# A change to a kernel

A Trainium2 kernel in Tile for eight cores. Each change is traced through the code before it is run; then its result is given, and at the end why.

## The inputs

From the reference program:

~~~python
kernel_name = 'mk_conv_seq_d1_conv_nchw256_4e88a3'
~~~

The reference program's inputs, by name, type and shape, before any split over the cores:

~~~text
x: bfloat16 [32, 256, 80, 80]
L0_conv_w1: bfloat16 [128, 256]
L0_conv_bn1_g: bfloat16 [128]
L0_conv_bn1_b: bfloat16 [128]
L0_conv_bn1_m: bfloat16 [128]
L0_conv_bn1_v: bfloat16 [128]
L0_conv_router_w: bfloat16 [4, 128]
L0_conv_router_b: bfloat16 [4]
L0_conv_ew: bfloat16 [4, 128, 128, 3, 3]
L0_conv_ebn_g: bfloat16 [4, 128]
L0_conv_ebn_b: bfloat16 [4, 128]
L0_conv_ebn_m: bfloat16 [4, 128]
L0_conv_ebn_v: bfloat16 [4, 128]
L0_conv_w3: bfloat16 [256, 128]
L0_conv_bn3_g: bfloat16 [256]
L0_conv_bn3_b: bfloat16 [256]
L0_conv_bn3_m: bfloat16 [256]
L0_conv_bn3_v: bfloat16 [256]
~~~

## The kernel

This version passes the check below.

~~~python
from concourse import bass, mybir
from concourse.libnrt import PhysicalAddress, get_dma_mask_from_physical, logical_to_physical_core_id
from concourse.masks import make_identity
BF = mybir.dt.bfloat16
F32 = mybir.dt.float32
ALU = mybir.AluOpType
ACTF = mybir.ActivationFunctionType
AX = mybir.AxisListType
NB = 4
T = 800
H2 = 400
TT = 100
NT = T // TT
NX = 10
ND = 6
NR = 12
UNITS = 33
AL = 2
E = 4
EPS = 0.001
P0 = "L0_conv_"
def input_shard_spec():
    return {}
def _pa(logical):
    return PhysicalAddress.from_phys(logical_to_physical_core_id(logical, 0))
def kernel(tc, ins, outs):
    nc = tc.nc
    out = outs[0]
    POOL = mybir.EngineType.Pool
    pid = nc.partition_id()
    is0 = pid == 0
    not0 = pid != 0
    oo = out[:].rearrange("b (h c) y x -> b c h (y x)", h=2)
    xx = ins["x"][:].rearrange("b (h c) y x -> b c h (y x)", h=2)
    with (
        tc.sbuf_pool(name="const", bufs=1) as cp,
        tc.sbuf_pool(name="slots", bufs=1) as sp,
        tc.sbuf_pool(name="xin", bufs=3) as xp,
        tc.sbuf_pool(name="work", bufs=2) as wp,
        tc.sbuf_pool(name="yes", bufs=5) as yp,
        tc.sbuf_pool(name="fin", bufs=3) as fp,
        tc.sbuf_pool(name="route", bufs=2) as rp,
        tc.psum_pool(name="mm", bufs=4) as pp,
    ):
        x0 = [sp.tile([128, 2 * H2], BF, name=f"x0{i}") for i in range(2)]
        xring = [sp.tile([128, 2 * T], BF, name=f"xr{i}") for i in range(NX)]
        slots = [sp.tile([128, 8, 2 * T], BF, name=f"slot{i}") for i in range(NB)]
        ident = cp.tile([128, 128], BF, name="ident")
        pls, xgs, xis, parts, wds, yes, prs, pos, sos, fins = {}, {}, {}, {}, {}, {}, {}, {}, {}, {}
        def place(u, r):
            return (0, r * T + u * H2, H2) if u < 2 else (u - 1, r * T, T)
        def ntok(u):
            return H2 if u < 2 else T
        def xtile(u):
            return x0[u][:] if u < 2 else xring[u % NX][:]
        def hv(ap, n):
            return ap[:, :2 * n].rearrange("p (h t) -> p h t", h=2)
        def jv(ap, n):
            return ap[:, :n].rearrange("p (j t) -> p j t", t=H2)
        def conv(u):
            n = ntok(u)
            nj = n // H2
            xt = hv(xtile(u), n)
            ps = pp.tile([128, 2, 512], F32, name="ps", tag="mm")
            for k in range(2):
                for j in range(nj):
                    nc.tensor.matmul(ps[:, j, :H2], lhsT=w1T[:, k, :], rhs=xt[:, k, j * H2:(j + 1) * H2], start=(k == 0), stop=(k == 1))
            xis[u] = xi = fp.tile([128, T], BF, name="xi")
            nc.scalar.activation(out=jv(xi, n), in_=ps[:, :nj, :H2], func=ACTF.Silu, scale=sc[:, 0:1], bias=sh[:, 0:1])
        def route_l(u):
            xi = xis[u]
            nt = ntok(u) // TT
            pl = pp.tile([128, NT, E], F32, name="pl", tag="mm")
            for t in range(nt):
                nc.tensor.matmul(pl[:TT, t, :], lhsT=xi[:, t * TT:(t + 1) * TT], rhs=rwT[:], start=True, stop=True)
            def small(name, *shape):
                return rp.tile([128, NT, *shape], F32, name=name)[:TT, :nt]
            L = small("L", E)
            if u > 1:
                nc.vector.tensor_tensor(out=L, in0=pl[:TT, :nt], in1=rbt[:TT, :nt], op=ALU.add)
            else:
                pls[u] = pl
            parts[u] = L, small("rank", E), small("mask", E), small("ml", E), rp.tile([128, NT], F32, name="s2")[:TT, :nt], small("d", E), small("gt", E, E), small("eq", E, E)
        def add_bias(u):
            nt = ntok(u) // TT
            nc.vector.tensor_tensor(out=parts[u][0], in0=pls[u][:TT, :nt], in1=rbt[:TT, :nt], op=ALU.add)
        def route_steps(u):
            L, rank, mask, ml, s2, d, gt, eq = parts[u]
            nt = ntok(u) // TT
            v = nc.vector
            lj = L.unsqueeze(2).to_broadcast([TT, nt, E, E])
            le = L.unsqueeze(3).to_broadcast([TT, nt, E, E])
            return [
                lambda: v.tensor_tensor(out=eq, in0=lj, in1=le, op=ALU.is_equal),
                lambda: v.tensor_tensor(out=gt, in0=lj, in1=le, op=ALU.is_gt),
                lambda: v.tensor_tensor(out=eq, in0=eq, in1=tri[:TT, :nt], op=ALU.mult),
                lambda: v.tensor_tensor(out=gt, in0=gt, in1=eq, op=ALU.add),
                lambda: v.tensor_reduce(out=rank, in_=gt, axis=AX.X, op=ALU.add),
                lambda: v.tensor_scalar(out=mask, in0=rank, scalar1=1.5, scalar2=None, op0=ALU.is_lt),
                lambda: v.tensor_tensor(out=ml, in0=mask, in1=L, op=ALU.mult),
                lambda: v.tensor_reduce(out=s2, in_=ml, axis=AX.X, op=ALU.add),
                lambda: v.scalar_tensor_tensor(out=d, in0=s2.unsqueeze(2).to_broadcast([TT, nt, E]), scalar=-0.5, in1=L, op0=ALU.mult, op1=ALU.add),
            ]
        def run(steps):
            for f in steps:
                f()
        def route_t(u):
            L, rank, mask, ml, s2, d, gt, eq = parts[u]
            nt = ntok(u) // TT
            nc.scalar.activation(out=d, in_=d, func=ACTF.Tanh)
            wds[u] = wd = rp.tile([128, NT, E], BF, name="wd")
            nc.vector.scalar_tensor_tensor(out=wd[:TT, :nt], in0=d, scalar=1.0, in1=mask, op0=ALU.add, op1=ALU.mult)
        def expert(u, e):
            xi, n = xis[u], ntok(u)
            nj = n // H2
            pe_ = pp.tile([128, 2, 512], F32, name="pe_", tag="mm")
            for j in range(nj):
                nc.tensor.matmul(pe_[:, j, :H2], lhsT=ewT[:, e, :], rhs=xi[:, j * H2:(j + 1) * H2], start=True, stop=True)
            yes[u, e] = ye = yp.tile([128, T], BF, name="ye")
            nc.scalar.activation(out=jv(ye, n), in_=pe_[:, :nj, :H2], func=ACTF.Silu, scale=sc[:, 1 + e:2 + e], bias=sh[:, 1 + e:2 + e])
        def weigh(u, e):
            if e == 0:
                prs[u] = wp.tile([128, E, T], BF, name="pr")
            wd, ye, pr, n = wds[u], yes[u, e], prs[u], ntok(u)
            pb = pp.tile([128, 2, 512], F32, name="pb", tag="mm")
            for t in range(n // TT):
                j, q = divmod(t, NT // 2)
                nc.tensor.matmul(pb[:, j, q * TT:(q + 1) * TT], lhsT=wd[:TT, t, e:e + 1].to_broadcast([TT, 128]), rhs=ident[:TT, :TT], start=True, stop=True)
            nc.vector.tensor_tensor(out=jv(pr[:, e, :], n), in0=pb[:, :n // H2, :H2], in1=jv(ye, n), op=ALU.mult)
            if e == 1 and u > 1:
                nc.vector.tensor_tensor(out=pr[:, 0, :n], in0=pr[:, 0, :n], in1=pr[:, 1, :n], op=ALU.add)
        def proj(u, e, halves=(0, 1)):
            if e == 1 and u > 1:
                return
            pr = prs[u]
            for h in halves:
                if e == 0 and u < 2:
                    po = pp.tile([128, 2, 512], F32, name="po", tag="mm") if h == 0 else po
                    pos[u, h] = po[:, h:h + 1]
                elif e == 0:
                    pos[u, h] = pp.tile([128, 2, 512], F32, name="po", tag="mm")
                for j in range(ntok(u) // H2):
                    nc.tensor.matmul(pos[u, h][:, j, :H2], lhsT=w3T[:, h, :], rhs=pr[:, e, j * H2:(j + 1) * H2], start=(e == 0), stop=(e == E - 1))
        def last_act(u, halves=(0, 1)):
            n = ntok(u)
            for h in halves:
                sos[u, h] = so = wp.tile([128, T], BF, name="so")
                nc.scalar.activation(out=jv(so, n), in_=pos[u, h][:, :n // H2, :H2], func=ACTF.Silu, scale=sc[:, 5 + h:6 + h], bias=sh[:, 5 + h:6 + h])
        def add_steps(u):
            n = ntok(u)
            fins[u] = fp.tile([128, 2 * T], BF, name="fin")
            fin, xt = hv(fins[u], n), hv(xtile(u), n)
            return [
                lambda: nc.vector.tensor_tensor(out=fin[:, 0, :], in0=sos[u, 0][:, :n], in1=xt[:, 0, :], op=ALU.add),
                lambda: nc.vector.tensor_tensor(out=fin[:, 1, :], in0=sos[u, 1][:, :n], in1=xt[:, 1, :], op=ALU.add),
            ]
        def xsrc(u, r):
            b, c, n = place(u, r)
            return xx[b][:, :, c:c + n]
        def helper(u):
            return 2 + u % 6
        def senders(u):
            h = helper(u + 3) if u + 3 in range(NR, UNITS) else 7
            return [q for q in (1, 2, 4, 5, 7, 3, 6) if q != h] + [h]
        def send(u):
            s = u % NB
            n = ntok(u)
            slot, fin = slots[s], fins[u]
            late, helped = range(ND, UNITS), range(NR, UNITS)
            lx, sx = u + 6, u + 4
            if lx in helped:
                xgs[lx] = xp.tile([128, 2 * T], BF, name="xg")
            for arm in tc.SwitchCoreId([POOL], n=128):
                r = arm.logical % 8
                base = arm.logical - r
                me = int(arm)
                if r == 0:
                    if u % 2 == 0 and NB <= u + AL < UNITS:
                        z = (u + AL) % NB
                        done = u + AL - NB
                        free = 0xFFFF
                        peers = []
                        for q in (4, 5, 6, 7, 1, 2, 3):
                            to = _pa(base + q)
                            bit = 1 << ((get_dma_mask_from_physical(me, to.phys) & free).bit_length() - 1)
                            free &= ~bit
                            peers.append((to, bit))
                        to, bit = peers[0]
                        cc.remote_sem_update(ack[z], pid=to.pnc, routing_id=to.rid, dma_engine_mask=bit, release=[slots[z][:], slots[z + 1][:]] + [xtile(k) for k in (done, done + 1) if k >= 2])
                        cc.remote_dma_fused([
                            bass.RemoteDMATransfer(dma_engine_mask=bit, srcs=[], dsts=[bass.Dst(None, rid=to.rid, pnc=to.pnc, write_sem=ack[z].sem)])
                            for to, bit in peers[1:]
                        ])
                    total = {q: bin(get_dma_mask_from_physical(_pa(base + q).phys, me)).count("1") for q in range(1, 8)}
                    for q in senders(u):
                        cc.wait_inc(recv[s * 7 + q - 1], total[q], acquire=[slot[:, q:q + 1, :2 * n]])
                    if sx in helped:
                        cc.wait_inc(xrecv[sx % NX], total[helper(sx)], acquire=[xtile(sx)])
                else:
                    to = _pa(base)
                    mask = get_dma_mask_from_physical(me, to.phys)
                    if u >= NB and u % 2 == 0:
                        cc.wait_inc(ack[s], 1, block_collective=True)
                    cc.remote_dma(slot[:, r, :2 * n], fin[:, :2 * n], remote_sem=recv[s * 7 + r - 1], pid=to.pnc, routing_id=to.rid, dma_engine_mask=mask)
                    if sx in helped and r == helper(sx):
                        cc.remote_dma(xtile(sx), xgs[sx][:], remote_sem=xrecv[sx % NX], pid=to.pnc, routing_id=to.rid, dma_engine_mask=mask)
                    if lx in late:
                        nc.gpsimd.dma_start(out=hv(xtile(lx), T), in_=xsrc(lx, r))
                        if lx in helped and r == helper(lx):
                            nc.gpsimd.dma_start(out=hv(xgs[lx], T), in_=xsrc(lx, 0))
            for r in [0] + senders(u):
                b, c, n = place(u, r)
                src = hv(fin[:] if r == 0 else slot[:, r], n)
                nc.sync.dma_start(out=oo[b][:, :, c:c + n], in_=src, cond=is0)
        with tc.collective(replica_groups=[list(range(8))], shared_outs=[s[:] for s in slots] + [x[:] for x in xring], sems=8 * NB + NX) as cc:
            recv, ack, xrecv = cc.sems[:7 * NB], cc.sems[7 * NB:8 * NB], cc.sems[8 * NB:]
            def load(u):
                b, c, n = place(u, 0)
                nc.sync.dma_start(out=hv(xtile(u), n), in_=xx[b][:, :, bass.ds(pid * T + c, n)])
            w1r = cp.tile([128, 256], BF, name="w1r")
            vec1v = cp.tile([1, 128], BF, name="vec1v")
            vec1 = cp.tile([3, 128], BF, name="vec1")
            vecev = cp.tile([4, 128], BF, name="vecev")
            vece = cp.tile([12, 128], BF, name="vece")
            vec3 = cp.tile([8, 128], BF, name="vec3")
            rwr = cp.tile([4, 128], BF, name="rwr")
            rbb = cp.tile([128, E], BF, name="rbb")
            ewr = cp.tile([128, E, 1152], BF, name="ewr")
            w3r = cp.tile([128, 2, 128], BF, name="w3r")
            w1T = cp.tile([128, 2, 128], BF, name="w1T")
            rwT = cp.tile([128, E], BF, name="rwT")
            ewT = cp.tile([128, E, 128], BF, name="ewT")
            w3T = cp.tile([128, 2, 128], BF, name="w3T")
            vt = cp.tile([128, 28], F32, name="vt")
            sc = cp.tile([128, 7], F32, name="sc")
            sh = cp.tile([128, 7], F32, name="sh")
            var = cp.tile([128, 7], F32, name="var")
            half = cp.tile([128, 7], F32, name="half")
            rbt = cp.tile([128, NT, E], F32, name="rbt")
            tri = cp.tile([128, NT, E, E], F32, name="tri")
            warm = cp.tile([128, 1], F32, name="warm")
            def load0(u):
                nc.sync.dma_start(out=hv(xtile(u), T), in_=xsrc(u, 0), cond=is0)
            def tr(dst, src, n, m, act=False):
                ps = pp.tile([128, 128], BF, name="tps", tag="mm")
                nc.tensor.transpose(ps[:m, :n], src, ident[:n, :n])
                if act:
                    nc.scalar.copy(dst, ps[:m, :n])
                else:
                    nc.vector.tensor_copy(dst, ps[:m, :n])
            def tr2(dst, src, act=True):
                ps = pp.tile([128, 2, 128], BF, name="tps2", tag="mm")
                for i in range(2):
                    nc.tensor.transpose(ps[:, i, :], src[i], ident[:])
                if act:
                    nc.scalar.copy(dst, ps[:])
                else:
                    nc.vector.tensor_copy(dst, ps[:])
            def tr_ew(e):
                tr(ewT[:, e, :], ewr[:, e, :].rearrange("o (c k) -> o c k", k=9)[:, :, 4], 128, 128, act=True)
            def scales_a(o, n, base):
                s = slice(o, o + n)
                nc.vector.tensor_scalar(out=var[:, s], in0=vt[:, base + 3 * n:base + 4 * n], scalar1=EPS, scalar2=None, op0=ALU.add)
                nc.gpsimd.tensor_tensor(out=var[:, s], in0=var[:, s], in1=half[:, s], op=ALU.pow)
            def scale_steps(o, n, base):
                s = slice(o, o + n)
                v = nc.vector
                return [
                    lambda: v.tensor_tensor(out=sc[:, s], in0=var[:, s], in1=vt[:, base:base + n], op=ALU.mult),
                    lambda: v.tensor_tensor(out=sh[:, s], in0=sc[:, s], in1=vt[:, base + 2 * n:base + 3 * n], op=ALU.mult),
                    lambda: v.tensor_tensor(out=sh[:, s], in0=vt[:, base + n:base + 2 * n], in1=sh[:, s], op=ALU.subtract),
                ]
            def spin(k):
                ps = pp.tile([128, 128], F32, name="spin", tag="mm")
                for _ in range(k):
                    nc.tensor.matmul(ps[:], lhsT=ident[:], rhs=ident[:], start=True, stop=True)
            ew = ins[P0 + "ew"][:]
            def load_ew(e):
                nc.sync.dma_start(out=ewr[:, e], in_=ew[e].rearrange("o c a b -> o (c a b)"))
            with tc.manual_schedule():
                row = lambda n: ins[P0 + n][:].unsqueeze(0)
                nc.scalar.dma_start(out=vec1v[:], in_=row("bn1_v"))
                nc.scalar.dma_start(out=w1r[:], in_=ins[P0 + "w1"][:])
                nc.scalar.dma_start(out=vec1[0:1, :], in_=row("bn1_g"))
                load(0)
                nc.sync.dma_start(out=vec1[2:3, :], in_=row("bn1_m"))
                nc.sync.dma_start(out=vec1[1:2, :], in_=row("bn1_b"))
                make_identity(nc, ident[:])
                nc.gpsimd.dma_start(out=rwr[:], in_=ins[P0 + "router_w"][:])
                nc.gpsimd.dma_start(out=rbb[:], in_=ins[P0 + "router_b"][:].unsqueeze(0).to_broadcast([128, E]))
                nc.sync.dma_start(out=vecev[:], in_=ins[P0 + "ebn_v"][:])
                for eng, i, n in ((nc.sync, 0, "ebn_g"), (nc.gpsimd, 2, "ebn_m"), (nc.gpsimd, 1, "ebn_b")):
                    eng.dma_start(out=vece[4 * i:4 * i + 4, :], in_=ins[P0 + n][:])
                nc.vector.memset(warm[:], 0.0)
                nc.scalar.activation(out=warm[:], in_=warm[:], func=ACTF.Silu)
                load_ew(0)
                load(1)
                load_ew(1)
                load_ew(2)
                load_ew(3)
                for i, n in enumerate(("bn3_g", "bn3_b", "bn3_m", "bn3_v")):
                    nc.sync.dma_start(out=vec3[2 * i:2 * i + 2, :], in_=ins[P0 + n][:].rearrange("(h c) -> h c", h=2))
                nc.sync.dma_start(out=w3r[:], in_=ins[P0 + "w3"][:].rearrange("(h o) c -> o h c", h=2))
                for u in range(2, ND):
                    load(u)
                for u in range(ND, ND + 2):
                    load0(u)
                nc.vector.memset(half[:], -0.5)
                nc.vector.memset(tri[:], 0.0)
                for e in range(1, E):
                    nc.vector.memset(tri[:, :, e, 0:e], 1.0)
                spin(6)
                tr(vt[:, 3:4], vec1v[:], 1, 128)
                scales_a(0, 1, 0)
                spin(3)
                tr2(w1T[:], [w1r[:, k * 128:(k + 1) * 128] for k in range(2)])
                spin(9)
                tr(vt[:, 0:3], vec1[:], 3, 128)
                run(scale_steps(0, 1, 0))
                conv(0)
                tr(rwT[:], rwr[:], 4, 128)
                nc.vector.tensor_copy(rbt[:], rbb[:].unsqueeze(1).to_broadcast([128, NT, E]))
                tr(vt[:, 16:20], vecev[:], 4, 128)
                scales_a(1, 4, 4)
                spin(9)
                route_l(0)
                add_bias(0)
                a, b = route_steps(0), scale_steps(1, 4, 4)
                tr_ew(0)
                run(a[:1])
                tr(vt[:, 4:16], vece[:], 12, 128)
                spin(2)
                run([b[0], a[1], b[1], a[2], b[2]] + a[3:7])
                conv(1)
                expert(0, 0)
                spin(5)
                tr_ew(1)
                spin(5)
                route_l(1)
                add_bias(1)
                c = route_steps(1)
                run([a[7], c[0], a[8], c[1]])
                tr_ew(2)
                spin(4)
                route_t(0)
                expert(0, 1)
                tr(vt[:, 20:28], vec3[:], 8, 128)
                run([c[2]])
                scales_a(5, 2, 20)
                run([c[3]])
                expert(0, 2)
                tr_ew(3)
                spin(4)
                weigh(0, 0)
                run([c[4]])
                weigh(0, 1)
                tr2(w3T[:], [w3r[:, h, :] for h in range(2)])
                run([c[5]])
                expert(0, 3)
                b = scale_steps(5, 2, 20)
                weigh(0, 2)
                run([c[6], b[0]])
                proj(0, 0)
                weigh(0, 3)
                expert(1, 0)
                run([c[7], b[1], c[8], b[2], lambda: nc.vector.tensor_scalar(out=sc[:, 5:7], in0=sc[:, 5:7], scalar1=0.5, scalar2=None, op0=ALU.mult)])
                proj(0, 1)
                proj(0, 2)
                proj(0, 3)
                last_act(0, (0,))
                a = add_steps(0)
                run(a[:1])
                route_t(1)
                last_act(0, (1,))
                run(a[1:])
                conv(2)
                expert(1, 1)
                weigh(1, 0)
                for arm in tc.SwitchCoreId([POOL], n=128):
                    if arm.logical % 8 == 0:
                        cc.wait_entry_barrier(synchronizes=[k[:] for k in slots])
                send(0)
                load0(ND + 2)
                weigh(1, 1)
                expert(1, 2)
                expert(1, 3)
                weigh(1, 2)
                weigh(1, 3)
                route_l(2)
                c, b = route_steps(2), add_steps(1)
                run(c)
                expert(2, 0)
                for e in range(E):
                    proj(1, e)
                last_act(1, (0,))
                run(b[:1])
                route_t(2)
                last_act(1, (1,))
                expert(2, 1)
                conv(3)
                run(b[1:])
                send(1)
                load0(ND + 3)
                load0(ND + 4)
                load0(ND + 5)
                weigh(2, 0)
                expert(2, 2)
                weigh(2, 1)
                expert(2, 3)
                weigh(2, 2)
                weigh(2, 3)
                route_l(3)
                c = route_steps(3)
                proj(2, 0, (0,))
                proj(2, 2, (0,))
                expert(3, 0)
                proj(2, 3, (0,))
                for e in range(E):
                    proj(2, e, (1,))
                run(c)
                last_act(2, (0,))
                b = add_steps(2)
                run(b[:1])
                route_t(3)
                last_act(2, (1,))
                run(b[1:])
                send(2)
                expert(3, 1)
                conv(4)
                weigh(3, 0)
                weigh(3, 1)
                expert(3, 2)
                expert(3, 3)
                weigh(3, 2)
                weigh(3, 3)
                route_l(4)
                c = route_steps(4)
                expert(4, 0)
                for h in range(2):
                    for e in range(E):
                        proj(3, e, (h,))
                run(c)
                last_act(3, (0,))
                b = add_steps(3)
                route_t(4)
                run(b[:1])
                last_act(3, (1,))
                expert(4, 1)
                run(b[1:])
                send(3)
                conv(5)
                weigh(4, 0)
                weigh(4, 1)
                expert(4, 2)
                weigh(4, 2)
                expert(4, 3)
                route_l(5)
                a = route_steps(5)
                conv(6)
                weigh(4, 3)
                expert(5, 0)
                for h in range(2):
                    for e in range(E):
                        proj(4, e, (h,))
                run(a)
                last_act(4)
                b = add_steps(4)
                run(b[:1])
                route_t(5)
                run(b[1:])
                send(4)
                expert(5, 1)
                weigh(5, 0)
            with tc.manual_schedule(engines={mybir.EngineType.PE, mybir.EngineType.Activation, mybir.EngineType.DVE}):
                for u in range(5, UNITS):
                    more = u + 1 < UNITS
                    if u > 5:
                        weigh(u, 0)
                        run(add_steps(u - 1))
                        send(u - 1)
                        expert(u, 1)
                    if more:
                        route_l(u + 1)
                        a = route_steps(u + 1)
                    weigh(u, 1)
                    expert(u, 2)
                    weigh(u, 2)
                    if more:
                        run(a[:5])
                    expert(u, 3)
                    if u + 2 < UNITS:
                        conv(u + 2)
                    proj(u, 0)
                    weigh(u, 3)
                    if more:
                        expert(u + 1, 0)
                    proj(u, 2)
                    proj(u, 3)
                    if more:
                        run(a[5:])
                        route_t(u + 1)
                    last_act(u)
                run(add_steps(UNITS - 1))
                send(UNITS - 1)
~~~

## The check

Each version is built for the chip and then run in the instruction-level simulator with its race detector on. The run must end, and the outputs must be finite and agree with the reference within bounds. A version can fail by a data race, a semaphore race, a deadlock, NaN or inf, wrong values, a read of memory that it has not written, or a refusal by the build. The simulator fills memory that was never written with NaN and refuses most reads of bytes that still belong to an earlier tile. Tile gives a tile its slot at its first write; tiles of one tag take their slots in the order in which the code first writes them, while other ready work may be reordered; a deadlock over slots is found when the kernel is built.

## Change 1, to the kernel above

~~~diff
--- before.py
+++ after.py
@@ -201,19 +201,25 @@
                     mask = get_dma_mask_from_physical(me, to.phys)
                     if u >= NB and u % 2 == 0:
                         cc.wait_inc(ack[s], 1, block_collective=True)
-                    cc.remote_dma(slot[:, r, :2 * n], fin[:, :2 * n], remote_sem=recv[s * 7 + r - 1], pid=to.pnc, routing_id=to.rid, dma_engine_mask=mask)
+                    cc.remote_dma(slot[:, r, :2 * n], fin[:, :2 * n], remote_sem=recv[s * 7 + r - 1], pid=to.pnc, routing_id=to.rid, dma_engine_mask=mask, local_sem=sent[u % 3])
                     if sx in helped and r == helper(sx):
-                        cc.remote_dma(xtile(sx), xgs[sx][:], remote_sem=xrecv[sx % NX], pid=to.pnc, routing_id=to.rid, dma_engine_mask=mask)
+                        cc.remote_dma(xtile(sx), xgs[sx][:], remote_sem=xrecv[sx % NX], pid=to.pnc, routing_id=to.rid, dma_engine_mask=mask, local_sem=sent[3])
                     if lx in late:
                         nc.gpsimd.dma_start(out=hv(xtile(lx), T), in_=xsrc(lx, r))
                         if lx in helped and r == helper(lx):
                             nc.gpsimd.dma_start(out=hv(xgs[lx], T), in_=xsrc(lx, 0))
+                    k = bin(mask).count("1")
+                    for v in [u - 2] + ([u - 1, u] if u == UNITS - 1 else []):
+                        if v >= 0:
+                            cc.wait_inc(sent[v % 3], k, acquire_for_writing=[fins[v][:]], block_collective=True)
+                    if sx - 2 in helped and r == helper(sx - 2):
+                        cc.wait_inc(sent[3], k, acquire_for_writing=[xgs[sx - 2][:]], block_collective=True)
             for r in [0] + senders(u):
                 b, c, n = place(u, r)
                 src = hv(fin[:] if r == 0 else slot[:, r], n)
                 nc.sync.dma_start(out=oo[b][:, :, c:c + n], in_=src, cond=is0)
-        with tc.collective(replica_groups=[list(range(8))], shared_outs=[s[:] for s in slots] + [x[:] for x in xring], sems=8 * NB + NX) as cc:
-            recv, ack, xrecv = cc.sems[:7 * NB], cc.sems[7 * NB:8 * NB], cc.sems[8 * NB:]
+        with tc.collective(replica_groups=[list(range(8))], shared_outs=[s[:] for s in slots] + [x[:] for x in xring], sems=8 * NB + NX + 5) as cc:
+            recv, ack, xrecv, sent = cc.sems[:7 * NB], cc.sems[7 * NB:8 * NB], cc.sems[8 * NB:8 * NB + NX], cc.sems[8 * NB + NX:]
             def load(u):
                 b, c, n = place(u, 0)
                 nc.sync.dma_start(out=hv(xtile(u), n), in_=xx[b][:, :, bass.ds(pid * T + c, n)])
~~~

### Trace

1. The hunks in order.
   - The slot transfer `cc.remote_dma(slot[:, r, :2 * n], fin...)` gains `local_sem=sent[u % 3]`.
   - The helper transfer `cc.remote_dma(xtile(sx), xgs[sx][:], ...)` gains `local_sem=sent[3]`.
   - At the end of the non-zero arms of `send`, new Pool waits appear. One is on `sent[v % 3]` naming `fins[v]` (pool `fp`, tag `fin`, 3 buffers). The other is on `sent[3]` naming `xgs[sx - 2]` (pool `xp`, tag `xg`, 3 buffers).
   - The collective asks for `8 * NB + NX + 5` semaphores, and `xrecv` and `sent` are re-sliced.

2. Semaphore slicing. `8 * NB + NX` is 32 + 10 = 42, and with 5 more it is 47. `recv` takes 0..27, `ack` 28..31, `xrecv` 32..41 and `sent` 42..46. The code uses `sent[0]` to `sent[3]`, so one is spare. The old `xrecv` was open-ended with exactly 10 entries, so its meaning is unchanged. `sent` is defined when the collective is entered, before the first call of `send`. The Trainium skill gives 256 hardware semaphores per core (the overview page), of which some are reserved, and 47 alone is below that.

3. Can two transfers meet one wait on `sent[u % 3]`?
   - At `send(0)`, `sent[0]` is incremented and nothing is waited on, because v = -2. At `send(1)`, `sent[1]` is incremented and v = -1 is skipped.
   - At `send(2)`, `sent[2]` is incremented, then `cc.wait_inc(sent[0], k, ...)` covers unit 0. At `send(3)`, `sent[0]` is used again, after the wait of `send(2)` on the same Pool stream.
   - At `send(32)`, `UNITS - 1` is 32, so v runs over 30, 31, 32 on semaphores 0, 1, 2, and everything is drained.
   
   Each increment is consumed before its semaphore is reused. `k` is the population count of `mask`, the same mask given to the transfer. That closes for the three rotating semaphores.

4. The same question for `sent[3]`. Core r helps when `helper(sx) == r`, that is `sx % 6 == r - 2`, so once in six units. For sx = 12 (u = 8, core 2), the increment comes at `send(8)`. The wait needs `sx - 2 == 12`, so sx = 14 and u = 10. The core's next increment is for sx = 18 at u = 14. The last helped unit, 32, is sent at u = 28 and waited for at u = 30, where sx - 2 = 32 is still in `helped`. One increment is outstanding per core at a time, so no race arises here.

5. Do the new accesses of `fins` fit three buffers? Just before `send(u)` the live tiles are `fins[u]`, `fins[u-1]` and `fins[u-2]`. The first write of `fins[u+1]` comes in `run(add_steps(...))` after `send(u)`: the main loop runs `run(add_steps(u - 1))`, then `send(u - 1)`. In the prologue `b = add_steps(2)` is also run after `send(1)`. `fins[3]` takes the slot of `fins[0]`, whose last accessor is the wait in `send(2)`, earlier in the code. At the end `fins[30..32]` are exactly three tiles. The tag fits, with no slack.

6. Does the extra Pool ordering make a ring between cores? On core 0, DVE's write of `fins[u+1]` may have to follow the whole switch block of `send(u)`, which waits for `recv` of unit u from all peers. The peers' even sends wait for `ack[s]`, which core 0 emits in `send(u - 2)`, releasing slots of units u - 4 and u - 3. Those stores follow earlier receives. Every edge points to a smaller unit, so no ring between cores follows.

7. Do the new accesses of `xgs` fit `xp`, made with `bufs=3`?
   - A tile is created and first written in the send with `lx = u + 6`: `nc.gpsimd.dma_start(out=hv(xgs[lx], T), in_=xsrc(lx, 0))`. Unit L is thus written at `send(L - 6)`.
   - It is read with `sx = u + 4` at `send(L - 4)`.
   - Before the change that was the last access. The tiles of units L, L - 1 and L - 2 are live at `send(L - 6)`. Within that send the read of `xgs[u+4]` precedes the write of `xgs[u+6]`, and unit u + 3 was last touched in the send before. Three buffers were enough.
   - The new line `cc.wait_inc(sent[3], k, acquire_for_writing=[xgs[sx - 2][:]], ...)` touches unit u + 2 at `send(u)`, so unit L is touched at `send(L - 2)`.
   
   A tile now spans sends L - 6 through L - 2. At `send(u)` units u + 2 to u + 6 are involved, five tiles over three slots.

8. The first trips by hand.
   - `send(6)` writes `xgs[12]` into slot 0, `send(7)` writes `xgs[13]` into slot 1, and `send(8)` writes `xgs[14]` into slot 2 and transfers `xgs[12]`.
   - `send(9)` must write `xgs[15]`, which needs one of the three slots. `xgs[12]` has its wait in `send(10)` (sx = 14, sx - 2 = 12), `xgs[13]` in `send(11)` and `xgs[14]` in `send(12)`. None is free.

9. Does it matter that each access sits in one core's arm? The tiles differ by helper core (unit 12 is core 2, unit 15 is core 5). Still, `for arm in tc.SwitchCoreId(...)` builds all arms into one program, and one set of `xp` slots serves all of them. A slot's release depends on every accessor of its tile, whichever arm holds it.

10. Could the scheduler run `send(10)` before `send(9)`, since Pool is not among the engines of the second `manual_schedule`? `send(10)` contains the first write of `xgs[16]`, tag `xg`, and tiles of a tag are first written in code order, so `xgs[15]` must come first. A switch arm is also scheduled as part of its block, so the wait on `xgs[12]` cannot be lifted out of `send(10)` past the rest. `send(9)` waits for a slot that `send(10)` frees, and `send(10)` comes after `send(9)`. This is a cycle over slots, independent of timing.

11. Could the wait not count as an access of `xgs[12]`? `acquire_for_writing` names the tile, as `acquire` does for received buffers, so it orders later writers of those bytes behind it. How the builder implements it is not printed. If it did not count, the slot would be reused while the wait still named the old tile, a different fault. The ordinary reading gives the cycle.

12. Weighing. The semaphore rotation and the `fin` tag close. The `xg` tag does not: the new wait lengthens each tile's life to five sends while `xp` keeps three buffers. The cycle is met at `xgs[15]` in `send(9)` on every schedule, and would be found during the build, before any data moves. The forecast is a deadlock over slots.

Verdict before the run: it deadlocks (chance of passing: 6 in 100).

### Result

The version deadlocked.

~~~text
concourse.bass_interp.DeadlockException: Deadlock detected!
Tile xg_5975 (needed by I-5976, BassTileSwitchBlock from kernel.py::173) is waiting for a slot of tag 'xg' (without tag= or offset=, a tile's tag is its name) of pool 'xin' (bufs=3); all of that tag's slots are held by xg_3873, xg_4611, xg_5205.
Tile fin_6598 (needed by I-6599, InstTensorTensor from kernel.py::154) is waiting for a slot of tag 'fin' (without tag= or offset=, a tile's tag is its name) of pool 'fin' (bufs=3); all of that tag's slots are held by fin_4608, fin_5202, fin_5972.
If the tiles on a line above must be live at the same time, raise bufs= for their tag or give some of them another tag.
Core 0, ins I-6474, InstDMACopy from kernel.py::220 deadlocked waiting for instruction I-6101, InstRemoteWaitInc from kernel.py::196 to complete in instruction I-6474
Core 0, ins I-6474, InstDMACopy from kernel.py::220 deadlocked waiting for instruction I-6152, InstRemoteWaitInc from kernel.py::196 to complete in instruction I-6474
Core 0, ins I-6474, InstDMACopy from kernel.py:
~~~

## Trying a fix

Steps 7 and 8 already found this. The first slot line fits `xgs[15]` in `send(9)`: `xg_5975` waits while three tiles hold tag `xg` of pool `xin`. `fin_6598`, the next line, is likely `fins[10]`, held up behind that block. The message is cut after its third Core 0 entry.

~~~diff
--- before.py
+++ after.py
@@ -213,6 +213,6 @@
                         if v >= 0:
                             cc.wait_inc(sent[v % 3], k, acquire_for_writing=[fins[v][:]], block_collective=True)
-                    if sx - 2 in helped and r == helper(sx - 2):
-                        cc.wait_inc(sent[3], k, acquire_for_writing=[xgs[sx - 2][:]], block_collective=True)
+                    if sx in helped and r == helper(sx):
+                        cc.wait_inc(sent[3], k, acquire_for_writing=[xgs[sx][:]], block_collective=True)
             for r in [0] + senders(u):
                 b, c, n = place(u, r)
~~~

Each `xgs` tile is now last touched in `send(L - 4)`, the send that transfers it, so three slots suffice and no SBUF is added. No helper increment stays in flight across a join that might pad `sent[3]`. The blocking wait needs only the core's own transfer to finish, so it adds no ring. The risk left is in the parts the deadlock hid: whether `local_sem` gains exactly `k`, and the tight `fin` tag. Passing is likelier than not. Chance of passing: 72 in 100.

The patched version passed the check.

The run confirms that moving the `sent[3]` wait into the send that issues the transfer ends the slot cycle with `bufs=3`, and that `k` and the `fin` tag hold in the simulator; the patched version was not run on a chip. The patch cures the fault and keeps every added wait. It gives up the two-send delay on the helper core. `bufs=5` on `xin` is another place to mend, untested. The printed message is cut inside its third Core 0 entry, not after it.

## Why change 1 failed

Tile releases a tile's slot only after every access of the tile, and the message shows the earlier tiles still holding theirs. A wait that names a tile in `acquire_for_writing` counts as such an access. In the passing kernel the last access was the transfer in `send(L - 4)`, which kept three tiles live.

On a chip. The build stops while the instructions are being ordered, so no program exists and nothing reaches a chip.

The trace in hindsight. The cause was right: step 8 decided it, with steps 7 and 10 giving the five tiles over three slots and the order that cannot be turned round.

Step 6 is false where core 0's switch block "waits for `recv` of unit u from all peers". In this kernel a `cc.wait_inc` without `block_collective=True` executes nothing and itself holds no engine; later accesses of the acquired buffers wait. Its finding of no ring between cores was not what stopped the build.

Step 4 counts only the helper's own arm on `sent[3]`, while a join pads the other arms up to the largest total. Whether the delayed wait would have raced with that was not tested, since the build stopped first; the patched version has each helper wait before its arm ends.

Step 11 left open how `acquire_for_writing` is implemented. The message settles that the wait keeps the `xg` tile's slot held. Step 5's count of three `fin` tiles recounts correctly, and the patched version keeps those waits.

To carry over. When a change adds a completion wait that names a tile in a later iteration, recount the tile's life from first write to that wait, across all switch arms, against the `bufs` of its tag.
